# A change to a kernel

A Trainium2 kernel in raw Bass. Each change is traced through the code before it is run; then its result is given, and at the end why.

## The inputs

From the reference program:

~~~python
kernel_name = 'mk_adaln_d1_jaxref_r4_bd4b18'
~~~

The reference program's inputs, by name, type and shape:

~~~text
L0_attn_x: float32 [8, 1024, 256]
L0_attn_A: float32 [256, 256]
L0_attn_B: float32 [256, 256]
L0_attn_C: float32 [256, 256]
L0_attn_gamma: float32 [256]
L0_attn_beta: float32 [256]
L0_ffn_wf: float32 [256, 256]
L0_ffn_uf: float32 [256, 256]
L0_ffn_bf: float32 [256]
L0_ffn_wi: float32 [256, 256]
L0_ffn_ui: float32 [256, 256]
L0_ffn_bi: float32 [256]
L0_ffn_wc: float32 [256, 256]
L0_ffn_uc: float32 [256, 256]
L0_ffn_bc: float32 [256]
L0_ffn_wo: float32 [256, 256]
L0_ffn_uo: float32 [256, 256]
L0_ffn_bo: float32 [256]
L0_ffn_in_c: float32 [256]
L0_c: float32 [8, 256]
L0_wmod: float32 [256, 1536]
~~~

## The kernel

This version passes the check below. Parts that the changes do not touch are left out, as marked.

~~~python
import concourse.bass as bass
from concourse import mybir
from contextlib import ExitStack
class At:
    def __init__(self, i, c):
        self.i, self.c = i, c
    def lin(self, k, c0=0):
        c = k * self.c + c0
        return c if isinstance(self.i, int) else self.i * (2 * k) + c
    def half(self, k, back, c0=0):
        c = k * ((self.c - back) // 2) + c0
        return c if isinstance(self.i, int) else self.i * k + c
def adaln_kernel(nc, x, A, B, C, gamma, beta, wf, uf, bf, wi, ui, bi, wc, uc, bc, wo, uo, bo, in_c, cond, wmod, out):
# ... lines 14 to 19 left out
    P = 128
    NB, S, D = x.shape
    K = P // NB
    L = S // K
    H = D // P
    SKIP = 16
    PAIRS = L // 2
    SP0 = SKIP // 2
    RP1 = PAIRS - SP0
    W = 2 * D
# ... lines 30 to 34 left out
    LATE = ["wf", "wi", "wc", "uf", "ui", "uc", "wo", "uo"]
    FIRST = ["cond", "ca", "x0", "sa", "B", "x1", "x2", "wm1", "A", "x3", "wm2", "x4", "C", "x5"]
    LOADS = {3: ["bias"], 4: ["x6"], 5: ["x7", "wf"], 6: ["wi"], 7: ["wc"], 8: ["uf"], 9: ["ui"], 10: ["uc"],
             11: ["wo"], 12: ["uo"], 13: ["tabs"]}
    RAW = 12
    THREE = 8
    TB = 16
    NT = L // TB
    HT = TB // 2
    POS = TB * K
# ... lines 45 to 47 left out
    NU = NT * NB
    U0 = UNITS1 - RP1 - R1LAG
    LATE1 = {32: (0, 1), 33: (2, 3), 34: (4, 5), 35: (6, 7)}
    CSEQ = [(0, 0, 0, 7), (0, 0, 2, 7), (0, 1, 0, 8), (0, 0, 4, 8), (0, 0, 6, 8), (0, 1, 2, 9), (0, 1, 4, 10), (0, 1, 6, 11)]
    CSEQ += [(T, j, 2 * q, 8 * T + 4 + 4 * j + q) for T in range(1, NT) for j in range(2) for q in range(4)]
# ... lines 53 to 62 stand in the diff
    wmod_v = wmod.rearrange("(k p) n -> p k n", p=P)
    h_park = nc.dram_tensor("h_park", [L, P, D], f32, kind="Internal").ap()
    h_park_t = h_park.rearrange("t (b k) d -> b t k d", b=NB)
    rows_d = nc.dram_tensor("rows_d", [NB, 4, D], f32, kind="Internal").ap()
    ctx = ExitStack()
    with ctx:
        def sb(name, shape, dt=f32):
            return ctx.enter_context(nc.sbuf_tensor(name, shape, dt))
        def sem(name):
            return ctx.enter_context(nc.semaphore(name))
        ident = sb("ident", [P, P])
# ... lines 74 to 76 left out
        AT = sb("AT", [P, H, D])
        uoT = sb("uoT", [P, H, D])
        SPLIT = ["C", "wf", "wi", "wc", "uf", "ui", "uc", "wo"]
        whi = {n: sb(n + "T_hi", [P, H, D], f32r) for n in SPLIT}
        wlo = {n: sb(n + "T_lo", [P, H, D], f32r) for n in SPLIT}
# ... lines 82 to 91 left out
        state = sb("state", [P, PAIRS * W])
        hsh = sb("hsh", [P, 2, H, NB, HT, K], f32r)
        hsl = sb("hsl", [P, 2, H, NB, HT, K], f32r)
        hs = sb("hs", [P, H, NB, 4, K])
        hi = sb("hi", [P, 2, H, POS], f32r)
        lo = sb("lo", [P, 2, H, POS], f32r)
        wx = sb("wx", [P, NWX, W])
        xin = sb("xin", [P, 2, W])
# ... lines 100 to 104 left out
        cst = sb("cst", [P, H, POS])
        chi = sb("chi", [P, H, POS], f32r)
        clo = sb("clo", [P, H, POS], f32r)
        uvec = sb("uvec", [P, W])
        tA = sb("tA", [P, 2, W])
        tW = sb("tW", [P, 2, D])
# ... lines 111 to 128 left out
        again = sb("again", [1, 1], i32)
# ... lines 130 to 158 left out
        psR, psC, psT, psF, psI, psG, psW, psO = (bank(n) for n in (
            "psR", "psC", "psT", "psF", "psI", "psG", "psW", "psO"))
        BANK = {"B": psI, "A": psG, "C": psI}
# ... lines 162 to 215 left out
        s_tW = [sem(f"s_tW{i}") for i in range(2)]
        s_tG = [sem(f"s_tG{i}") for i in range(2)]
        s_h = [sem(f"s_hin{i}") for i in range(3)]
        s_r = sem("s_r")
        s_pre = sem("s_pre")
# ... lines 221 to 224 left out
        s_C = sem("s_C")
        s_z = sem("s_z")
# ... lines 227 to 245 left out
        s_lo = sem("s_lo")
# ... lines 247 to 249 left out
        s_g = sem("s_g")
# ... lines 251 to 255 left out
        s_U = sem("s_U")
        s_u = sem("s_u")
        s_W = sem("s_W")
        s_wx = sem("s_wx")
        s_ua = sem("s_ua")
        s_ot = sem("s_ot")
        s_ob = sem("s_ob")
# ... lines 263 to 268 stand in the diff
        s_oz = sem("s_oz")
        s_fin = sem("s_fin")
        s_out = sem("s_out")
        k_diff = sem("k_diff")
        k_sum = sem("k_sum")
        k_flag = sem("k_flag")
        s_apart = sem("s_apart")
        of_start = [*q_w.values(), *q_wm.values(), q_cond, q_bias, q_wT, q_whi, q_wlo, q_lT, q_lhi, q_llo, q_sig,
                    q_silu, q_scTp, q_scT, q_mod, q_tab, q_col, q_colt, q_rowT, q_cb, q_rows, q_sbc, q_wob, q_wobr, q_wobd, q_gb, q_shr, q_shc, q_bias0,
                    *a_x, *a_xp, a_stats, a_mv, a_ve, a_rstd, a_tmp, a_h, *a_park, *a_park3, a_T, a_hT,
                    a_hl, a_sc, a_B, a_xb, a_r, a_pre, a_tanh, a_end]
# ... lines 280 to 286 stand in the diff
            return list(zip(cuts, cuts[1:] + [end]))
        RUNS1 = ranges([*range(max(LOADS) + 2), *range(RP1, UNITS1)], UNITS1)
        def walk(eng, runs, unit):
# ... lines 290 to 305 left out
        def row(p, off=0, n=W):
            return state[:, bass.ds(p * W + off, n)]
        def xb_of(t, m):
            return state[:, (t // 2) * W + m * D + (t % 2) * P:(t // 2) * W + m * D + (t % 2 + 1) * P]
# ... lines 310 to 315 left out
        def tiles_of(n):
            b = n % NB
            return state[:, (n // NB) * HT * W:(n // NB + 1) * HT * W].rearrange("p (j b d) -> p j b d", j=2, b=NB)[:, :, b, :]
        def two(t):
            return t.rearrange("p (j d) -> p j d", j=2)
        def both(t):
            return t.rearrange("p (o d) -> p o d", o=1).broadcast_to([P, 2, D])
        def projected(T, j, b=None):
            return 1 + max(c for c, (t, i, first, _) in enumerate(CSEQ) if (t, i) == (T, j) and b in (None, first))
        def gb_of(o):
            i = o - LAST
            if i < 0:
# ... lines 328 to 338 stand in the diff
            eng.sem_inc(s_apart, 1)
        def rounds(eng, body, name):
            left = eng.alloc_register("rounds_" + name)
            eng.reg_mov(left, K)
            with eng.Fori(0, left) as r:
                body()
                eng.wait_ge(k_flag, 1)
                eng.reg_mov(left, eng.value_load(again[0:1, 0:1], min_val=0, max_val=K))
# ... lines 347 to 350 left out
        def _(sp):
            weights = dict(zip(("A", "B", "C", "wf", "wi", "wc", "uf", "ui", "uc", "wo", "uo"),
                               (A, B, C, wf, wi, wc, uf, ui, uc, wo, uo)))
            def load(what):
                if what == "cond":
                    sp.dma_start(cn, cond).then_inc(q_cond, 16)
                elif what == "ca":
                    sp.dma_start(wm[0][:, :, D:W], wmod_v[:, :, D:W]).then_inc(q_wm["ca"], 16)
                elif what == "sa":
                    sp.dma_start(wm[0][:, :, 0:D], wmod_v[:, :, 0:D]).then_inc(q_wm["sa"], 16)
                elif what in ("wm1", "wm2"):
                    j = int(what[2])
                    sp.dma_start(wm[j], wmod_v[:, :, j * W:(j + 1) * W]).then_inc(q_wm[what], 16)
                elif what[0] == "x":
# ... lines 365 to 368 left out
                    sp.dma_start(tile1(i), x_v[:, (SP0 + i) * W:(SP0 + i + 1) * W]).then_inc(done, 16)
                elif what == "bias":
                    for dst, src in ((bias[:, 0, :], bf), (bias[:, 1, :], bi), (bias[:, 2, :], bc), (c0[:, :], in_c)):
                        sp.dma_start(dst, src.rearrange("(m p) -> p m", p=P),
                                     allow_slow_non_contiguous=True).then_inc(q_bias, 16)
                    for dst, src in ((gamma_b, gamma), (beta_b, beta), (bo_b, bo)):
                        sp.dma_start(dst, src.rearrange("(o n) -> o n", o=1).broadcast_to([NB, D])).then_inc(q_bias, 16)
# ... lines 376 to 395 left out
            def steps(n, j):
                first = (n // NB) * TB + j * HT
                return slice(first, first + HT)
            def load_h(c):
                T, j, b, _ = CSEQ[c]
                if c >= 3:
                    sp.wait_ge(s_z, c - 2)
                for i in range(2):
                    sp.dma_start(hin[:, c % 3, i * D:(i + 1) * D],
                                 h_park_t[b + i, T * TB + j * HT:T * TB + (j + 1) * HT, :, :]).then_inc(s_h[c % 3], 16)
            def load_x(m):
                if m >= 2:
                    sp.wait_ge(s_x1, m - 1)
                for j in range(2):
                    sp.dma_start(xin[:, m % 2, j * D:(j + 1) * D],
                                 x_t[m % NB, steps(m, j), :, :]).then_inc(s_x[m % 2], 16)
                sp.dma_start(tA[:, m % 2, :],
                             rows_d[m % NB:m % NB + 1, 0:2, :].rearrange("o i d -> o (i d)").broadcast_to([P, W])
                             ).then_inc(s_tA[m % 2], 16)
            def load_w(n):
                if n == 0:
                    sp.wait_ge(q_wobd, 16)
                if n >= 2:
                    sp.wait_ge(s_wx, n - 1)
                sp.dma_start(tW[:, n % 2, :], rows_d[n % NB:n % NB + 1, 3, :].broadcast_to([P, D])).then_inc(s_tW[n % 2], 16)
            def load_g(o):
                if o >= 2:
                    sp.wait_ge(s_ob, o - 1)
                sp.dma_start(tG[:, o % 2, :], rows_d[o % NB:o % NB + 1, 2, :].broadcast_to([P, D])).then_inc(s_tG[o % 2], 16)
            def load_last():
                sp.wait_ge(s_z, len(CSEQ))
                sp.wait_ge(s_x1, NU)
                for i in range(3):
                    sp.dma_start(two(hin[:, i, :]), rows_d[2 * i:2 * i + 2, 2, :].rearrange("(o b) d -> o b d", o=1)
                                 .broadcast_to([P, 2, D])).then_inc(s_tL, 16)
                sp.dma_start(two(xin[:, 0, :]), rows_d[6:8, 2, :].rearrange("(o b) d -> o b d", o=1)
                             .broadcast_to([P, 2, D])).then_inc(s_tL, 16)
# ... lines 433 to 442 stand in the diff
            def unit2(u):
                if u == U0:
                    load_h(0)
# ... lines 446 to 451 left out
                for c, (_, _, _, at) in enumerate(CSEQ):
                    if c >= 5 and at == u + 2:
                        load_h(c)
                if has(u, ML + 1, NU - 2):
# ... lines 456 to 460 left out
                if has(u, XL, NU - 1):
                    load_w(u - XL + 1)
                if has(u, OL - 1, LAST):
                    load_g(u - OL + 1)
                if u == XL + NU - 1:
                    load_last()
                if has(u, OL, LAST):
                    store(u - OL)
                if u == OL:
                    clear(of_start)
            left = sp.alloc_register("rounds_sp")
            sp.reg_mov(left, K)
            with sp.Fori(0, left) as r:
# ... lines 474 to 479 left out
                    sp.wait_ge(a_park[i], 16 * ((PAIRS - THREE) // 2))
                sp.wait_ge(a_T, PAIRS)
                sp.wait_ge(a_tmp, 2 * PAIRS)
# ... lines 483 to 494 stand in the diff
                sp.wait_ge(s_out, 32 * NU)
                clear([s_out])
                sp.sem_inc(r_next, 1)
        @block.gpsimd
        def _(pool):
            pool.memset(ident[:, :], 0.0).then_inc(q_ident, 1)
            pool.wait_ge(q_ident, 1)
            pool.affine_select(out=ident[:, :], in_=ident[:, :], compare_op=ALU.not_equal, fill=1.0, base=0,
# ... lines 503 to 509 left out
            def tables(i):
                given = mods[:, 0:4:3, :]
                if i == 0:
                    pool.wait_ge(q_col, 2)
                    pool.tensor_scalar(signs[:, 0:2, :], given, 0.0, 2.0, ALU.is_ge, ALU.mult).then_inc(q_colt, 1)
                elif i == 1:
                    pool.wait_ge(q_colt, 1)
                    pool.tensor_scalar(signs[:, 0:2, :], signs[:, 0:2, :], -1.0, None, ALU.add).then_inc(q_colt, 1)
                elif i == 2:
                    pool.wait_ge(q_colt, 2)
                    pool.tensor_tensor(sizes[:, 0:2, :], signs[:, 0:2, :], given, ALU.mult).then_inc(q_colt, 1)
                elif i == 3:
                    pool.wait_ge(q_colt, 3)
                    pool.tensor_scalar(sizes[:, 0:2, :], sizes[:, 0:2, :], 0.25, None, ALU.max).then_inc(q_colt, 1)
                elif i == 4:
                    pool.wait_ge(q_colt, 4)
                    pool.tensor_tensor(sizes[:, 0, :], sizes[:, 0, :], signs[:, 0, :], ALU.mult).then_inc(q_colt, 1)
                    pool.tensor_tensor(rows[:, 2, :], sizes[:, 1, :], signs[:, 1, :], ALU.mult).then_inc(q_colt, 1)
                else:
                    pool.wait_ge(q_bias, 16 * 7)
                    pool.wait_ge(q_colt, 6)
                    pool.tensor_tensor(rows[:, i - 5, :], sizes[:, 0, :], (gamma_b, beta_b)[i - 5], ALU.mult).then_inc(q_colt, 1)
# ... lines 532 to 557 left out
            def unit2(u):
# ... lines 559 to 565 left out
                if norm:
                    pool.wait_ge(s_mvA, 2 * m + 2)
                    pool.tensor_tensor(veA[:, :], mvA[:, :, 1], epst[:, :], ALU.add).then_inc(s_veA, 1)
# ... lines 569 to 573 left out
                    pool.tensor_tensor(nmA[:, :], ngA[:, :], rstdA[:, :], ALU.mult).then_inc(s_nA, 1)
                if has(o, 0, LAST):
                    pool.wait_ge(s_ot, o + 1)
                    pool.wait_ge(s_tG[o % 2], 16 * (o // 2 + 1))
                    t = two(wx[:, o % NWX, :])
                    pool.tensor_tensor(t, t, both(gb_of(o)), ALU.mult).then_inc(s_ob, 1)
                if norm:
                    pool.wait_ge(s_zn, 2 * m + 2)
                    pool.tensor_tensor(two(zn[:, :]), two(zn[:, :]), both(tA[:, m % 2, 0:D]), ALU.mult).then_inc(s_zg, 1)
                if has(u, U0, PAIRS - U0) and u != ML:
                    if o >= 0:
                        pool.wait_ge(s_fin, o + 1)
                    elif norm:
                        pool.wait_ge(s_x1, m + 1)
                    low(u)
                if has(o + 1, 0, LAST):
                    if o >= 0:
                        pool.wait_ge(s_fin, o + 1)
                    pool.wait_ge(s_wx, o + 2)
                    pool.wait_ge(s_u, (o + 1) // NB + 1)
                    t = wx[:, (o + 1) % NWX, :]
                    pool.tensor_tensor(t, t, uvec[:, :], ALU.add).then_inc(s_ua, 1)
                if norm:
                    pool.wait_ge(s_mvB, 2 * m + 2)
                    pool.tensor_tensor(veB[:, :], mvB[:, :, 1], epst[:, :], ALU.add).then_inc(s_veB, 1)
                    pool.wait_ge(s_veB, m + 1)
                    pool.wait_ge(s_xn, 2 * m)
                    pool.tensor_tensor(rstdB[:, :], veB[:, :], mhalf[:, :], ALU.pow).then_inc(s_rB, 1)
                    pool.wait_ge(s_rB, m + 1)
                    pool.wait_ge(s_ngB, m + 1)
                    pool.tensor_tensor(nmB[:, :], ngB[:, :], rstdB[:, :], ALU.mult).then_inc(s_nB, 1)
# ... lines 605 to 610 stand in the diff
                    pool.wait_ge(s_ot, LAST + TANHS.index(o) + 1)
# ... lines 612 to 617 stand in the diff
                    unit2(u)
                last_outputs()
            rounds(pool, body, "pool")
        @block.scalar
        def _(act):
# ... lines 623 to 625 left out
            def weight(name):
                act.wait_ge(q_wT, EARLY.index(name) + 1)
                src = BANK[name][:, :].rearrange("p (k d) -> p k d", k=H)
                dst = whi[name] if name in whi else AT
                act.activation(dst[:, :, :], src, ACT.Copy).then_inc(q_whi, 1)
            def late(i):
                act.wait_ge(q_lT, i + 1)
                dst = whi[LATE[i]] if LATE[i] in whi else uoT
                act.activation(dst[:, :, :], LBANK[i % 2][:, :].rearrange("p (k d) -> p k d", k=H), ACT.Copy).then_inc(q_lhi, 1)
# ... lines 635 to 637 left out
            def tanhs(v, tt):
                for m in range(H):
                    act.wait_ge(a_pre, v.lin(4, -4 * R1LAG + 2 * tt + m + 1))
                    act.activation(hs[:, m, :, tt, :], by_chunk(pre[:, m * P:(m + 1) * P]), ACT.Tanh).then_inc(a_tanh, 1)
            def unit1(v, ref):
# ... lines 643 to 667 left out
                if has(ref, 1, PAIRS):
                    act.wait_ge(a_rstd, v.lin(1))
                    for tt in range(2):
                        act.wait_ge(a_tmp, v.lin(2, tt - 1))
                        h = htok(ref - 1)[:, tt * D:(tt + 1) * D]
                        act.activation(h, h, ACT.Copy, scale=rstd[:, tt:tt + 1]).then_inc(a_sc, 1)
                if ref == 3:
                    act.wait_ge(q_mod, 3)
                    act.activation(mods[:, 0:2, :], psF[0:NB, :].rearrange("b (i d) -> b i d", i=2), ACT.Copy).then_inc(q_col, 1)
# ... lines 677 to 680 left out
            def step(t):
                if t >= 4:
                    act.wait_ge(s_hsl, (t - 4) // 2 + 1)
                if t < 2 * XL:
                    for m in range(H):
                        act.wait_ge(s_pre, 2 * t + m + 1)
                        act.activation(hs[:, m, :, t % 4, :], by_chunk(pre[:, m * P:(m + 1) * P]), ACT.Tanh).then_inc(s_tanh, 1)
                else:
                    act.wait_ge(s_pre, 2 * t + 2)
                    act.activation(hs[:, :, :, t % 4, :], by_half(pre[:, :]), ACT.Tanh).then_inc(s_tanh, H)
            def high(p):
                act.wait_ge(s_tanh, 4 * p + 4)
                if p >= 8:
                    act.wait_ge(s_C, projected(p // 8 - 1, p // 4 % 2))
                j, t = p // 4 % 2, p % 4 * 2
                act.activation(pair_of(hsh[:, j], t), pair_of(hs, 2 * p % 4), ACT.Copy).then_inc(s_hsh, 1)
            def normal(dst, m, nm, rstd, done):
                for j in range(2):
                    act.activation(dst[:, j * D:(j + 1) * D], tiles_of(m)[:, j, :], ACT.Identity, bias=nm[:, j:j + 1],
# ... lines 700 to 704 left out
            def ng_of(m):
                act.wait_ge(s_mvB, 2 * m + 2)
                act.wait_ge(s_nB, m)
                act.activation(ngB[:, :], mvB[:, :, 0], ACT.Copy, scale=-1.0).then_inc(s_ngB, 1)
            def hi_of(n):
# ... lines 710 to 719 stand in the diff
                m, n, o = u - ML, u - XL, u - OL
                if u == ML + 1:
                    ng_of(0)
# ... lines 723 to 727 left out
                if has(m - 1, 1, NU - 1):
                    xn_of(m - 1)
                if has(n - 1, 0, NU) and (n - 1) % NB < NB - 1:
                    act.wait_ge(s_c, n)
                    act.activation(chi[:, :, :], cst[:, :, :], ACT.Copy).then_inc(s_chi, 1)
                if has(o, 0, LAST):
                    act.wait_ge(s_ua, o + 1)
                    act.activation(wx[:, o % NWX, :], wx[:, o % NWX, :], ACT.Tanh).then_inc(s_ot, 1)
# ... lines 736 to 738 left out
                if has(m, 0, NU):
                    act.wait_ge(s_mvA, 2 * m + 2)
                    act.wait_ge(s_nA, m)
                    act.activation(ngA[:, :], mvA[:, :, 0], ACT.Copy, scale=-1.0).then_inc(s_ngA, 1)
# ... lines 743 to 747 left out
                if u == ML:
                    for i, src in enumerate((psW[0:NB, :], psI[0:NB, 0:D])):
                        act.wait_ge(q_gb, 3 + i)
                        act.activation(shr[:, 2 * i:2 * i + 2 - i, :], src.rearrange("b (i d) -> b i d", d=D), ACT.Copy).then_inc(q_shr, 1)
                if has(n + 1, 1, NU - 1):
# ... lines 753 to 755 left out
                if has(n, NB, LAST) and n % NB == 0:
                    g = n // NB - 1
                    act.wait_ge(s_U, g + 1)
                    act.wait_ge(s_ua, NB * g)
                    act.activation(uvec[:, :], psO[:, :], ACT.Copy).then_inc(s_u, 1)
                if has(n, 0, NU):
# ... lines 762 to 765 left out
                    for i, (dst, src, fn, s) in enumerate(((psF[:, :], psF, ACT.Sigmoid, s_f), (psI[:, :], psI, ACT.Sigmoid, s_i),
                                                           (gg[:, :, :].rearrange("p m n -> p (m n)"), psG, ACT.Tanh, s_g))):
                        act.wait_ge(s_gate[i], n + 1)
                        for m_ in range(H):
                            act.activation(dst[:, m_ * POS:(m_ + 1) * POS], src[:, m_ * POS:(m_ + 1) * POS], fn,
# ... lines 771 to 789 stand in the diff
                for u in range(U0, UNITS2):
                    unit2(u)
                last_outputs()
            rounds(act, body, "act")
        @block.vector
        def _(dve):
# ... lines 796 to 798 left out
            def prepare():
                dve.wait_ge(q_sig, 1)
                dve.tensor_tensor(csig, cn, csig, ALU.mult).then_inc(q_silu, 1)
                dve.wait_ge(q_scTp, 1)
                dve.tensor_copy(scE, psR[:, 0:H * NB].rearrange("p (k b o) -> p k b o", k=H, o=1)
                                .broadcast_to([P, H, NB, K])).then_inc(q_scT, 1)
                dve.tensor_copy(scT, psR[:, 0:H * NB].rearrange("p (k b) -> p k b", k=H)).then_inc(q_scT, 1)
# ... lines 806 to 809 left out
                dve.tensor_scalar(ca1, psC[:, D:W], 1.0, None, ALU.add).then_inc(q_tab, 1)
                dve.wait_ge(q_tab, 1)
            def weight_low(i, name):
                dve.wait_ge(q_whi, EARLY.index(name) + 1)
                dve.tensor_tensor(wlo[name][:, :, :], BANK[name][:, :].rearrange("p (k d) -> p k d", k=H),
                                  whi[name][:, :, :].bitcast(f32), ALU.subtract).then_inc(q_wlo, 1)
            def split_tables():
# ... lines 817 to 823 left out
                dve.tensor_tensor(sbT_lo[:, :, :], sbT[:, :, :], sbT_hi[:, :, :].bitcast(f32), ALU.subtract).then_inc(q_sbc, 1)
# ... lines 825 to 838 left out
            def unit1(v, ref):
                rec, norm, ahead = has(ref, R1LAG, RP1), has(ref, 1, PAIRS), ref >= RP1 + R1LAG
                p = ref - RP1 - R1LAG
                src, dst = tile1(ref - 1), htok(ref - 1)
# ... lines 843 to 862 left out
                if norm:
# ... lines 864 to 874 left out
                    if 3 <= pair < THREE + 2:
                        last = max(p for p in range(min(pair, THREE)) if p % 3 == (pair % 3 if pair < THREE else pair % 2))
# ... lines 877 to 952 left out
            def unit2(u):
# ... lines 954 to 965 left out
                elif has(n - 1, 0, NU):
                    dve.wait_ge(s_i, 2 * n)
                    dve.wait_ge(s_g, 2 * n)
                    i2 = psI[:, :].rearrange("p (m n) -> p m n", m=H)
                    dve.tensor_tensor(i2, i2, gg[:, :, :], ALU.mult).then_inc(s_ig, 1)
                    dve.wait_ge(s_fc, n)
                    dve.wait_ge(s_ig, n)
                    if (n - 1) % NB == 0:
                        dve.wait_ge(s_U, (n - 1) // NB)
                    else:
                        dve.wait_ge(s_chi, n_chi(n - 2))
                    dve.tensor_tensor(cst[:, :, :], i2, gf[:, :, :], ALU.add).then_inc(s_c, 1)
                if has(m, 1, NU - 1) and m % NB:
# ... lines 979 to 981 left out
                elif here:
                    projected_tiles(here[0])
                if has(m, 1, NU - 1) and m % NB == 0:
                    mean_var(m)
                if has(n - 1, 0, NU) and (n - 1) % NB < NB - 1:
                    dve.wait_ge(s_chi, n_chi(n - 1))
                    dve.tensor_tensor(clo[:, :, :], cst[:, :, :], chi[:, :, :].bitcast(f32), ALU.subtract).then_inc(s_clo, 1)
# ... lines 989 to 998 left out
                if u == ML + 1:
                    dve.wait_ge(q_gb, 1)
                    dve.tensor_tensor(rows[:, 3, :], psG[0:NB, 0:D], bo_b, ALU.add).then_inc(q_wobr, 1)
# ... lines 1002 to 1010 stand in the diff
                                      bias[:, :, :].rearrange("p n (m o) -> p n m o", o=1).broadcast_to([P, 3, H, NB]),
                                      ALU.add).then_inc(q_bias0, 1)
                if has(m, 1, NU - 1):
                    scaled_rows(m)
                if has(o, 0, LAST):
                    dve.wait_ge(s_ob, o + 1)
                    dve.tensor_tensor(tiles_of(o), two(wx[:, o % NWX, :]), tiles_of(o), ALU.add).then_inc(s_fin, 1)
                if has(m, 1, NU - 1):
                    row_stats(m)
                if has(n, 0, NU):
                    dve.wait_ge(s_f, 2 * n + 2)
                    prev = cst[:, :, :]
# ... lines 1023 to 1031 stand in the diff
                    dve.wait_ge(k_diff, 1)
                    near = hs[:, 0, 0:4, :, :].rearrange("p b t k -> p (b t k)")
                    dve.tensor_scalar(near, pre[:, :], -TOL, None, ALU.is_ge).then_inc(k_diff, 1)
                    dve.wait_ge(k_diff, 2)
                    dve.scalar_tensor_tensor(pre[:, :], pre[:, :], TOL, near, ALU.is_le, ALU.mult).then_inc(k_diff, 1)
                    dve.wait_ge(k_diff, 3)
                    dve.reduce_sum(cnt[:, :], pre[:, :], AX.X).then_inc(k_diff, 1)
                if u == PAIRS + 9:
                    dve.wait_ge(k_sum, 1)
                    dve.tensor_scalar(miss[:, :], psT[0:1, 0:1], P * D - 0.5, float(K), ALU.is_lt, ALU.mult).then_inc(k_diff, 1)
                    dve.wait_ge(k_diff, 5)
                    dve.tensor_copy(again[:, :], miss[:, :]).then_inc(k_flag, 1)
            def last_state():
                for m in range(H):
                    dve.wait_ge(s_i, 2 * NU - 1 + m)
                    dve.wait_ge(s_g, 2 * NU - 1 + m)
                    i2 = psI[:, m * POS:(m + 1) * POS]
                    dve.tensor_tensor(i2, i2, gg[:, m, :], ALU.mult).then_inc(s_ig, 1)
                    dve.wait_ge(s_fc, NU)
                    dve.wait_ge(s_ig, NU + m)
                    dve.wait_ge(s_chi, n_chi(NU - 2))
                    dve.tensor_tensor(cst[:, m, :], i2, gf[:, m, :], ALU.add).then_inc(s_cl, 1)
            def last_outputs():
# ... lines 1055 to 1071 stand in the diff
                walk(dve, RUNS1, unit1)
                dve.wait_ge(a_xb, PAIRS)
                for u in range(U0, UNITS2):
                    unit2(u)
# ... lines 1076 to 1078 left out
        def _(pe):
            pe.wait_ge(q_ident, 7)
            def table(what, ps, first):
                pe.wait_ge(q_wm[what], 16)
                for k in range(H):
                    last = pe.matmul(ps, scE[:, k, :, :].rearrange("p b n -> p (b n)"), wm[0][:, k, first:first + D],
                                     start=(k == 0), stop=(k == H - 1))
                last.then_inc(q_mod, 1)
            def batch_rows(j):
                pe.wait_ge(q_wm[f"wm{j}"], 16)
                pe.wait_ge(q_scT, 2)
                for k in range(H):
                    last = pe.matmul((psF, psR)[j - 1][0:NB, :], scT[:, k, :], wm[j][:, k, :], start=(k == 0), stop=(k == H - 1))
                last.then_inc(q_mod, 1)
            def batch_columns():
                pe.wait_ge(q_col, 2)
                pe.wait_ge(q_whi, 2)
                for i in range(2):
                    for m in range(H):
                        at = (i * H + m) * NB
                        last = pe.transpose(psG[:, at:at + NB], mods[:, 2 - i, m * P:(m + 1) * P], ident[0:NB, 0:NB])
                last.then_inc(q_rowT, 1)
            def transposes(bank, name):
                pe.wait_ge(q_w[name], 16)
                for k in range(H):
                    for m in range(H):
                        ins = pe.transpose(bank[:, k * D + m * P:k * D + (m + 1) * P],
                                           raw[name][:, m, k * P:(k + 1) * P], ident[:, :])
# ... lines 1107 to 1122 left out
            def prepare():
                pe.wait_ge(q_silu, 1)
                for k in range(H):
                    last = pe.transpose(psR[:, k * NB:(k + 1) * NB], csig[:, k * P:(k + 1) * P], ident[0:NB, 0:NB])
# ... lines 1127 to 1142 left out
            def unit1(v, ref):
# ... lines 1144 to 1155 left out
                def times_b(back, first, end):
# ... lines 1157 to 1166 left out
                    for n in range(first, end):
                        m, k = n // (3 * H), n // 3 % H
                        w, h = ((whi, hmT_hi), (whi, hmT_lo), (wlo, hmT_hi))[n % 3]
                        ps = (psW, psO)[(ref - back) % 2]
                        last = pe.matmul(ps[:, m * 2 * P:(m + 1) * 2 * P], w["B"][:, k, m * P:(m + 1) * P],
# ... lines 1172 to 1181 left out
                if has(ref, 2, PAIRS):
# ... lines 1183 to 1185 left out
                    for tt in range(2):
                        pe.wait_ge(a_h, v.lin(2, tt - 3))
                        for m in range(H):
                            last = pe.transpose((psT, psC)[ref % 2][:, m * 2 * P + tt * P:m * 2 * P + (tt + 1) * P],
# ... lines 1190 to 1202 left out
            def step(t):
                separate = t < 2 * XL
                for k in range(H):
# ... lines 1206 to 1209 left out
                    for m in range(H):
                        if separate and k == 0 and m == 1 and t > 0:
                            pe.wait_ge(s_pre, 2 * t)
                        ps = (psR, psF)[m][:, 0:P] if separate else psR[:, m * P:(m + 1) * P]
                        ins = pe.matmul(ps, AT[:, k, m * P:(m + 1) * P], hs[:, k, :, (t - 1) % 4, :],
                                        start=(k == 0 and (separate or m == 0)),
                                        stop=(k == H - 1 and (separate or m == H - 1)), skip_group_check=True)
# ... lines 1217 to 1220 left out
            def project(c, first=0, end=2):
                T, j, b, _ = CSEQ[c]
# ... lines 1223 to 1227 left out
                if c >= 2:
                    pe.wait_ge(s_z, c - 1)
                ps = (psC, psO)[c % 2]
                if c % 2 and c >= 15:
                    pe.wait_ge(s_u, (c - 15) // 8 + 1)
                for i in range(first, end):
                    n = 0
                    for k in range(H):
# ... lines 1236 to 1242 stand in the diff
                n = 0
                for m in range(H):
                    for k in range(H):
                        for w, xx in ((whi, xhi), (whi, xlo), (wlo, xhi)):
                            n += 1
                            last = pe.matmul(ps[:, at + m * columns:at + (m + 1) * columns],
                                             w[name][:, k, m * P:(m + 1) * P], xx[:, k, :],
                                             start=(start and n == 1), stop=(stop and n == 6 * H), skip_group_check=True)
                return last
            def gate_x(n, i):
                if n == 0 and i == 0:
                    pe.wait_ge(s_pre, 4 * XL)
# ... lines 1255 to 1257 left out
                    pe.wait_ge(q_bias0, 1)
                if i == 0:
                    pe.wait_ge(s_hi, 2 * n + 2)
# ... lines 1261 to 1267 stand in the diff
                if i == 0:
                    pe.wait_ge(s_chi, n_chi(n - 1))
                    pe.wait_ge(s_clo, n_chi(n - 1))
                split3((psF, psI, psG)[i], ("uf", "ui", "uc")[i], chi[:, :, :], clo[:, :, :], False, True).then_inc(s_gate[i], 1)
            def tokens(m):
                pe.wait_ge(s_xn, 2 * m + 2)
                if m > 0:
                    pe.wait_ge(s_hi, 2 * m)
                    pe.wait_ge(s_lo, 2 * m)
                for k in range(H):
                    for j in range(2):
                        last = pe.transpose(psT[:, k * POS + j * P:k * POS + (j + 1) * P],
# ... lines 1280 to 1300 stand in the diff
                pe.wait_ge(s_z, min(8 * g + 14, 8 * NT))
# ... lines 1302 to 1308 stand in the diff
                pe.wait_ge(q_llo, len(LATE) - 1)
                pe.wait_ge(q_sbc, 5)
                pe.wait_ge(a_xb, PAIRS)
                n = 0
                for k in range(H):
                    for s, w in ((sbT_hi, whi), (sbT_hi, wlo), (sbT_lo, whi)):
                        n += 1
                        last = pe.matmul(psG[0:NB, 0:D], s[:, k, :], w["wo"][:, k, :], start=(n == 1), stop=(n == 3 * H))
                last.then_inc(q_gb, 1)
            def shift_row(i):
                ps = (psW[0:NB, 0:D], psW[0:NB, D:W], psI[0:NB, 0:D])[i]
                n = 0
                for name, shi, slo in ((("wf", "wi", "wc")[i], sbT_hi, sbT_lo), (("uf", "ui", "uc")[i], c0z_hi, c0z_lo)):
                    for k in range(H):
                        for w, few in ((whi, shi), (whi, slo), (wlo, shi)):
                            n += 1
                            last = pe.matmul(ps, few[:, k, :], w[name][:, k, :], start=(n == 1), stop=(n == 12))
                last.then_inc(q_gb, 1)
            def shift_columns():
                pe.wait_ge(q_shr, 2)
                for i in range(3):
                    for m in range(H):
                        at = D + (i * H + m) * NB
                        last = pe.transpose(psI[:, at:at + NB], shr[:, i, m * P:(m + 1) * P], ident[0:NB, 0:NB])
                last.then_inc(q_shc, 1)
            def unit2(u):
                n = u - XL
                x, rec = has(n, 0, NU), has(u, U0, PAIRS - U0)
                here = [c for c in range(len(CSEQ)) if CSEQ[c][3] == u]
# ... lines 1338 to 1344 left out
                elif here:
# ... lines 1346 to 1361 left out
                if x:
                    gate_x(n, 1)
                if has(n, 0, NU - 1):
# ... lines 1365 to 1392 stand in the diff
                for u in range(U0, UNITS2):
                    unit2(u)
                last_outputs()
# ... lines 1396 to 1415 left out
~~~

## The check

Each version is built for the chip and then run in the instruction-level simulator with its race detector on. The run must end, and the outputs must be finite and agree with the reference within bounds. A version can fail by a data race, a semaphore race, a deadlock, NaN or inf, wrong values, a read of memory that it has not written, or a refusal by the build. The simulator fills memory that was never written with NaN and refuses most reads of bytes that still belong to an earlier tile.

## Change 1, to the kernel above

~~~diff
--- before.py
+++ after.py
@@ -53,10 +53,10 @@
     UNITS2 = NU + XL + 1
     NWX = 11
     LAST = NU - NB
-    ON_POOL = (LAST, LAST + 2, NU - 1)
+    ON_POOL = (LAST, LAST + 2)
     HELD = NU - 4
-    TANHS = (LAST + 1, LAST, LAST + 3, LAST + 2, *range(HELD, NU))
-    STORES = (LAST + 1, LAST, LAST + 3, LAST + 4, LAST + 2, LAST + 5, LAST + 6, LAST + 7)
+    ON_DVE = (LAST + 1, LAST + 3, HELD, HELD + 1, HELD + 2)
+    TANHS = (LAST + 1, LAST + 3, LAST, HELD, LAST + 2, HELD + 1, HELD + 2)
     x_v = x.rearrange("b (k t) d -> (b k) (t d)", k=K)
     x_t = x.rearrange("b (k t) d -> b t k d", k=K)
     out_t = out.rearrange("b (k t) d -> b t k d", k=K)
@@ -263,6 +263,7 @@
         s_cl = sem("s_cl")
         s_Ul = sem("s_Ul")
         s_uz = sem("s_uz")
+        s_up = sem("s_up")
         s_ub = sem("s_ub")
         s_fp = sem("s_fp")
         s_tL = sem("s_tL")
@@ -280,7 +281,7 @@
         of_middle = [*s_x, *s_tA, *s_tW, *s_h, s_r, s_pre, s_tanh, s_hsh, s_hsl, s_skip, s_C, s_z, s_stA, s_mvA, s_veA, s_rA, s_ngA, s_nA,
                      s_zn, s_xg, s_zg, s_x1, s_stB, s_mvB, s_veB, s_rB, s_ngB, s_nB, s_xn, s_T, s_hi, s_lo, *s_gate,
                      s_f, s_i, s_g, s_fc, s_ig, s_c, s_chi, s_clo, k_diff, k_sum]
-        of_end = [s_U, s_u, s_W, s_wx, s_ua, s_ot, s_ob, s_cl, s_Ul, s_uz, s_ub, s_oz, s_tL, s_fin, s_fp, *s_tG, k_flag, s_apart]
+        of_end = [s_U, s_u, s_W, s_wx, s_ua, s_ot, s_ob, s_cl, s_Ul, s_uz, s_up, s_ub, s_oz, s_tL, s_fin, s_fp, *s_tG, k_flag, s_apart]
         r_over = sem("r_over")
         r_next = sem("r_next")
         def ranges(cuts, end):
@@ -328,11 +329,20 @@
                 return tG[:, o % 2, :]
             return hin[:, i // 2, i % 2 * D:(i % 2 + 1) * D] if i < 6 else xin[:, 0, (i - 6) * D:(i - 5) * D]
         def sum_of(o):
-            return wx[:, o % NWX, :] if o < HELD else (psC, psR, psO, psW)[o - HELD][:, :]
+            return wx[:, o % NWX, :] if o < HELD else (psC, psO, psW, psR)[o - HELD][:, :]
         def tanh_of(o):
             if o < LAST or o in ON_POOL:
                 return wx[:, o % NWX, :]
             return {LAST + 1: psF, LAST + 3: psI}[o][:, :] if o < HELD else sum_of(o)
+        def split_of(n, few, state_of):
+            if n < NU - 2:
+                return few[:, n % 2, :, :]
+            i = (n - NU + 2) * H * POS
+            return state_of[:, 0].rearrange("p m b t k -> p (m b t k)")[:, i:i + H * POS].rearrange("p (k n) -> p k n", k=H)
+        def hi_at(n):
+            return split_of(n, hi, hsh)
+        def lo_at(n):
+            return split_of(n, lo, hsl)
         def n_chi(n):
             return n - n // NB + 1
         def apart(eng):
@@ -433,10 +443,8 @@
             def store(o):
                 if o < LAST:
                     sp.wait_ge(s_fin, o + 1)
-                elif o in ON_POOL:
-                    sp.wait_ge(s_fp, ON_POOL.index(o) + 1)
                 else:
-                    sp.wait_ge(s_fin, LAST + len([i for i in range(LAST, o + 1) if i not in ON_POOL]))
+                    sp.wait_ge(s_fin, LAST + ON_DVE.index(o) + 1)
                 for j in range(2):
                     sp.dma_start(out_t[o % NB, steps(o, j), :, :],
                                  tiles_of(o)[:, j, :]).then_inc(s_out, 16)
@@ -483,12 +491,14 @@
                 sp.wait_ge(q_rows, 16)
                 for u in range(U0, UNITS2):
                     unit2(u)
+                sp.wait_ge(k_flag, 1)
+                sp.reg_mov(left, sp.value_load(again[0:1, 0:1], min_val=0, max_val=K))
                 sp.wait_ge(s_Ul, 2)
                 clear(of_middle)
-                sp.wait_ge(k_flag, 1)
-                sp.reg_mov(left, sp.value_load(again[0:1, 0:1], min_val=0, max_val=K))
-                for o in STORES:
+                for o in ON_DVE:
                     store(o)
+                sp.wait_ge(s_fin, LAST + len(ON_DVE) + 1)
+                sp.dma_start(out_t[(NU - 1) % NB, steps(NU - 1, 0), :, :], tiles_of(NU - 1)[:, 0, :]).then_inc(s_out, 16)
                 sp.wait_ge(r_over, r * 4 + 4)
                 apart(sp)
                 clear(of_end)
@@ -605,6 +615,9 @@
                 if has(m, 1, NU - 2):
                     xg_of(m + 1)
             def last_outputs():
+                pool.wait_ge(s_u, NT + 1)
+                for o in ON_POOL:
+                    pool.tensor_tensor(sum_of(o), sum_of(o), uvec[:, :], ALU.add).then_inc(s_up, 1)
                 pool.wait_ge(s_tL, 16 * 4)
                 for i, o in enumerate(ON_POOL):
                     t = two(tanh_of(o))
@@ -612,6 +625,11 @@
                     pool.tensor_tensor(t, t, both(gb_of(o)), ALU.mult).then_inc(s_ob, 1)
                     pool.wait_ge(s_ob, LAST + i + 1)
                     pool.tensor_tensor(tiles_of(o), t, tiles_of(o), ALU.add).then_inc(s_fp, 1)
+                t = wx[:, (NU - 1) % NWX, D:W]
+                pool.wait_ge(s_ot, LAST + len(TANHS) + 1)
+                pool.tensor_tensor(t, t, gb_of(NU - 1), ALU.mult).then_inc(s_ob, 1)
+                pool.wait_ge(s_ob, LAST + len(ON_POOL) + 1)
+                pool.tensor_tensor(tiles_of(NU - 1)[:, 1, :], t, tiles_of(NU - 1)[:, 1, :], ALU.add).then_inc(s_fp, 1)
             def body():
                 walk(pool, RUNS1, unit1)
                 for u in range(U0, UNITS2):
@@ -710,10 +728,12 @@
                 act.wait_ge(s_T, n + 1)
                 if n == 0:
                     act.wait_ge(q_cb, 2)
-                if n >= 2:
+                if n >= NU - 2:
+                    act.wait_ge(s_C, len(CSEQ))
+                elif n >= 2:
                     act.wait_ge(s_W, n - 1)
                 for k in range(H):
-                    act.activation(hi[:, n % 2, k, :], psT[:, k * POS:(k + 1) * POS], ACT.Copy,
+                    act.activation(hi_at(n)[:, k, :], psT[:, k * POS:(k + 1) * POS], ACT.Copy,
                                    scale=cb1T[:, k, n % NB:n % NB + 1]).then_inc(s_hi, 1)
             def unit2(u):
                 rec = has(u, U0, PAIRS - U0)
@@ -771,19 +791,33 @@
                                            bias=biasT[:, i, m_, n % NB:n % NB + 1]).then_inc(s, 1)
                 if has(m, 1, NU - 1):
                     ng_of(m)
+            def last_steps(j):
+                return slice((NT - 1) * TB + j * HT, (NT - 1) * TB + (j + 1) * HT)
+            def store(i):
+                act.wait_ge(s_fp, i + 1)
+                for j in range(2):
+                    act.dma_start(out_t[ON_POOL[i] % NB, last_steps(j), :, :], tiles_of(ON_POOL[i])[:, j, :]).then_inc(s_out, 16)
             def last_outputs():
                 act.wait_ge(s_ua, LAST)
                 for j, src in enumerate((psF, psG)):
                     act.wait_ge(s_Ul, j + 1)
                     act.activation(uvec[:, j * D:(j + 1) * D], src[:, 0:D], ACT.Copy).then_inc(s_u, 1)
                 for i, o in enumerate(TANHS):
-                    if o < HELD:
-                        act.wait_ge(s_uz, i + 1)
-                        src = tanh_of(o)
+                    if o in ON_POOL:
+                        act.wait_ge(s_up, ON_POOL.index(o) + 1)
+                    elif o < HELD:
+                        act.wait_ge(s_uz, ON_DVE.index(o) + 1)
                     else:
                         act.wait_ge(s_ub, o - HELD + 1)
-                        src = sum_of(o)
-                    act.activation(tanh_of(o), src, ACT.Tanh).then_inc(s_ot, 1)
+                    act.activation(tanh_of(o), tanh_of(o), ACT.Tanh).then_inc(s_ot, 1)
+                    if o == HELD + 1:
+                        store(0)
+                act.wait_ge(s_ub, 4)
+                act.activation(wx[:, (NU - 1) % NWX, D:W], psR[:, D:W], ACT.Tanh).then_inc(s_ot, 1)
+                act.activation(psR[:, 0:D], psR[:, 0:D], ACT.Tanh).then_inc(s_ot, 1)
+                store(1)
+                act.wait_ge(s_fp, len(ON_POOL) + 1)
+                act.dma_start(out_t[(NU - 1) % NB, last_steps(1), :, :], tiles_of(NU - 1)[:, 1, :]).then_inc(s_out, 16)
             def body():
                 prepare()
                 walk(act, RUNS1, unit1)
@@ -1002,9 +1036,9 @@
                 if has(n + 1, 0, NU):
                     dve.wait_ge(s_hi, 2 * n + 4)
                     for k in range(H):
-                        dve.scalar_tensor_tensor(lo[:, (n + 1) % 2, k, :], psT[:, k * POS:(k + 1) * POS],
+                        dve.scalar_tensor_tensor(lo_at(n + 1)[:, k, :], psT[:, k * POS:(k + 1) * POS],
                                                  cb1T[:, k, (n + 1) % NB:(n + 1) % NB + 1],
-                                                 hi[:, (n + 1) % 2, k, :].bitcast(f32), ALU.mult, ALU.subtract).then_inc(s_lo, 1)
+                                                 hi_at(n + 1)[:, k, :].bitcast(f32), ALU.mult, ALU.subtract).then_inc(s_lo, 1)
                 if u == XL - 1:
                     dve.wait_ge(q_shc, 1)
                     dve.tensor_tensor(biasT[:, :, :, :], psI[:, D:D + 3 * H * NB].rearrange("p (n m b) -> p n m b", n=3, m=H),
@@ -1023,9 +1057,19 @@
                     if n % NB == 0:
                         prev = c0[:, :].rearrange("p (m o) -> p m o", o=1).broadcast_to([P, H, POS])
                     dve.tensor_tensor(gf[:, :, :], psF[:, :].rearrange("p (m n) -> p m n", m=H), prev, ALU.mult).then_inc(s_fc, 1)
-                    dve.wait_ge(s_W, n + 1)
-                    dve.wait_ge(s_tW[n % 2], 16 * (n // 2 + 1))
-                    dve.tensor_tensor(two(sum_of(n)), two(sum_of(n) if n >= HELD else psW[:, :]), both(tW[:, n % 2, :]), ALU.add).then_inc(s_wx, 1)
+                    if n < HELD:
+                        dve.wait_ge(s_W, n + 1)
+                        dve.wait_ge(s_tW[n % 2], 16 * (n // 2 + 1))
+                        dve.tensor_tensor(two(sum_of(n)), two(psW[:, :]), both(tW[:, n % 2, :]), ALU.add).then_inc(s_wx, 1)
+                    elif n < NU - 1:
+                        if n == HELD:
+                            dve.wait_ge(s_z, len(CSEQ))
+                        elif n == HELD + 1:
+                            dve.wait_ge(s_u, NT - 1)
+                        else:
+                            dve.wait_ge(s_wx, HELD)
+                        dve.wait_ge(s_tW[n % 2], 16 * (n // 2 + 1))
+                        dve.tensor_copy(two(sum_of(n)), both(tW[:, n % 2, :])).then_inc(s_wx, 1)
                 if u == PAIRS + 8:
                     dve.wait_ge(s_hsl, PAIRS)
                     dve.tensor_tensor(by_half(pre[:, :]), hs[:, :, :, (L - 1) % 4, :], by_half(h_end[:, :]), ALU.subtract).then_inc(k_diff, 1)
@@ -1055,17 +1099,22 @@
                 for j in range(2):
                     dve.wait_ge(s_u, NT + j)
                     half = slice(j * D, (j + 1) * D)
-                    for o in TANHS[0:4]:
+                    for o in ON_DVE[0:2]:
                         last = dve.tensor_tensor(tanh_of(o)[:, half], uvec[:, half], sum_of(o)[:, half], ALU.add)
                         if j:
                             last.then_inc(s_uz, 1)
                 dve.wait_ge(s_tL, 16 * 4)
-                for i, o in enumerate(o for o in range(LAST, NU) if o not in ON_POOL):
+                for i, o in enumerate(ON_DVE):
                     t = two(tanh_of(o))
                     dve.wait_ge(s_ot, LAST + TANHS.index(o) + 1)
                     dve.tensor_tensor(t, t, both(gb_of(o)), ALU.mult).then_inc(s_oz, 1)
                     dve.wait_ge(s_oz, i + 1)
                     dve.tensor_tensor(tiles_of(o), t, tiles_of(o), ALU.add).then_inc(s_fin, 1)
+                t = psR[:, 0:D]
+                dve.wait_ge(s_ot, LAST + len(TANHS) + 2)
+                dve.tensor_tensor(t, t, gb_of(NU - 1), ALU.mult).then_inc(s_oz, 1)
+                dve.wait_ge(s_oz, len(ON_DVE) + 1)
+                dve.tensor_tensor(tiles_of(NU - 1)[:, 0, :], t, tiles_of(NU - 1)[:, 0, :], ALU.add).then_inc(s_fin, 1)
             def body():
                 prepare()
                 dve.tensor_copy(hs[:, :, :, 1, :], by_half(h_skip[:, :])).then_inc(a_end, 1)
@@ -1236,7 +1285,7 @@
                         for h, w in ((hsh, whi), (hsh, wlo), (hsl, whi)):
                             n += 1
                             last = pe.matmul(ps[:, i * D:(i + 1) * D], h[:, j, k, b + i, :, :].rearrange("p t k -> p (t k)"), w["C"][:, k, :],
-                                             start=(n == 1), stop=(n == 3 * H))
+                                             start=(n == 1 and i == 0), stop=(n == 3 * H), skip_group_check=True)
                 if end == 2:
                     last.then_inc(s_C, 1)
             def split3(ps, name, xhi, xlo, start, stop, at=0, columns=POS):
@@ -1261,7 +1310,7 @@
                     pe.wait_ge(s_lo, 2 * n + 2)
                 if n > 0:
                     pe.wait_ge((s_fc, s_c, s_g)[i], (n, n, 2 * n)[i])
-                last = split3((psF, psI, psG)[i], ("wf", "wi", "wc")[i], hi[:, n % 2, :, :], lo[:, n % 2, :, :], True, n % NB == 0)
+                last = split3((psF, psI, psG)[i], ("wf", "wi", "wc")[i], hi_at(n), lo_at(n), True, n % NB == 0)
                 if n % NB == 0:
                     last.then_inc(s_gate[i], 1)
             def gate_c(n, i):
@@ -1280,21 +1329,21 @@
                                             xn2[:, j * D + k * P:j * D + (k + 1) * P], ident[:, :])
                 last.then_inc(s_T, 1)
             def times_wo(n):
-                if n > 0:
-                    pe.wait_ge(s_wx, n)
-                ps = psW
-                if n >= HELD:
+                if n < HELD:
+                    if n > 0:
+                        pe.wait_ge(s_wx, n)
+                    ps = psW
+                else:
+                    if n < NU - 1:
+                        pe.wait_ge(s_wx, n + 1)
                     ps = sum_of(n)
-                    pe.wait_ge(s_z, len(CSEQ))
-                    pe.wait_ge(s_pre, 2 * L)
-                    pe.wait_ge(s_u, NT - 1)
                 for j in range(2):
                     c = 0
                     for k in range(H):
-                        for h, w in ((hi, whi), (hi, wlo), (lo, whi)):
+                        for h, w in ((hi_at(n), whi), (hi_at(n), wlo), (lo_at(n), whi)):
                             c += 1
-                            last = pe.matmul(ps[:, j * D:(j + 1) * D], h[:, n % 2, k, j * P:(j + 1) * P], w["wo"][:, k, :],
-                                             start=(c == 1 and j == 0), stop=(c == 3 * H), skip_group_check=True)
+                            last = pe.matmul(ps[:, j * D:(j + 1) * D], h[:, k, j * P:(j + 1) * P], w["wo"][:, k, :],
+                                             start=(n < HELD and c == 1 and j == 0), stop=(c == 3 * H), skip_group_check=True)
                 last.then_inc(s_W, 1)
             def times_uo(g):
                 pe.wait_ge(s_c, NB * (g + 1))
@@ -1302,7 +1351,7 @@
                 for j in range(2):
                     for k in range(H):
                         last = pe.matmul(psO[:, j * D:(j + 1) * D], cst[:, k, j * P:(j + 1) * P], uoT[:, k, :],
-                                         start=(k == 0), stop=(k == H - 1))
+                                         start=(k == 0 and j == 0), stop=(k == H - 1), skip_group_check=True)
                 last.then_inc(s_U, 1)
             def shift_wo():
                 pe.wait_ge(q_lhi, len(LATE))
@@ -1365,28 +1414,43 @@
                     tokens(n + 1)
                 if has(n, NB, NU - NB) and n % NB == 0:
                     times_uo(n // NB - 1)
-                if x:
+                if x and n < HELD:
                     times_wo(n)
+                if n == NU - 1:
+                    pe.wait_ge(s_pre, 2 * L)
+                    pe.wait_ge(s_tW[n % 2], 16 * (n // 2 + 1))
                 if u == PAIRS + 9:
                     pe.wait_ge(k_diff, 4)
                     pe.matmul(psT[0:1, 0:1], cnt[:, :], ones[:, :], start=True, stop=True).then_inc(k_sum, 1)
                 if x and n % NB:
                     for i in range(3):
                         gate_c(n, i)
+            def add_u(o):
+                for j in range(2):
+                    if o == HELD:
+                        pe.wait_ge(s_u, NT + j)
+                    last = pe.matmul(sum_of(o)[:, j * D:(j + 1) * D], ident[:, :], uvec[:, j * D:(j + 1) * D],
+                                     start=False, stop=True, skip_group_check=True)
+                last.then_inc(s_ub, 1)
             def last_outputs():
-                for j, dst in enumerate((psF, psG)):
-                    for k in range(H):
-                        pe.wait_ge(s_cl, k + 1)
-                        last = pe.matmul(dst[:, 0:D], cst[:, k, j * P:(j + 1) * P], uoT[:, k, :], start=(k == 0), stop=(k == H - 1))
-                    last.then_inc(s_Ul, 1)
-                pe.wait_ge(s_wx, NU)
+                times_wo(HELD)
+                for k in range(H):
+                    pe.wait_ge(s_cl, k + 1)
+                    for j, dst in enumerate((psF, psG)):
+                        last = pe.matmul(dst[:, 0:D], cst[:, k, j * P:(j + 1) * P], uoT[:, k, :],
+                                         start=(k == 0), stop=(k == H - 1), skip_group_check=True)
+                        if k == H - 1:
+                            last.then_inc(s_Ul, 1)
+                times_wo(HELD + 1)
+                add_u(HELD)
+                times_wo(HELD + 2)
+                add_u(HELD + 1)
                 for j in range(2):
-                    pe.wait_ge(s_u, NT + j)
-                    for o in range(HELD, NU):
-                        last = pe.matmul(sum_of(o)[:, j * D:(j + 1) * D], ident[:, :], uvec[:, j * D:(j + 1) * D],
-                                         start=False, stop=True, skip_group_check=True)
-                        if j:
-                            last.then_inc(s_ub, 1)
+                    pe.matmul(psR[:, j * D:(j + 1) * D], ident[:, :], tW[:, (NU - 1) % 2, :], start=(j == 0), stop=False,
+                              skip_group_check=True)
+                times_wo(NU - 1)
+                add_u(HELD + 2)
+                add_u(NU - 1)
             def body():
                 prepare()
                 walk(pe, RUNS1, unit1)
~~~

### Trace

1. Hunks in order.
- Constants: ON_POOL drops to two tiles, ON_DVE has five, TANHS has seven, STORES goes.
- s_up is new and joins of_end.
- sum_of maps HELD..NU-1 to psC, psO, psW, psR; hi_at/lo_at send n = NU-2 and NU-1 into hsh[:,0]/hsl[:,0].
- SP: store waits, k_flag moved before the clear, half store of tile NU-1.
- Pool: adds uvec to two wx tiles, finishes half 1 of tile NU-1.
- ACT: hi_of guard, new tanh order, own stores.
- DVE: lo target, tW seeds copied into PSUM for HELD..NU-2, half 0 of tile NU-1.
- PE: project and times_uo start flags, times_wo(n>=HELD) deferred, add_u, loops over j and k swapped for psF/psG.

2. Sizes. P=128, NB=8, K=16, POS=256. The row layouts (psW[:, D:W], k blocks of D and of POS in one bank) give D=256, W=512, H=2. NT is kept symbolic (the printed input shape gives NT=4); the numbers below take NT=2 as an example, which gives NU=16, LAST=8, HELD=12, len(CSEQ)=16.

3. Does hsh[:,0] hold two split tiles? It has 2\*8\*8\*16 = 2048 elements; each tile takes H\*POS=512, at 0 and 512. Its last reader is a projection with j=0. ACT waits `s_C >= len(CSEQ)`, and DVE writes lo only after `s_hi >= 2*n + 4`, so Pool's earlier hsl writes come first through PE and ACT. Bytes and order both hold.

4. Are slots of hi reused too soon? n=12 waits s_W>=11 (times_wo(10) done) and n=13 waits s_W>=12 (times_wo(11) done). Tiles 12 and 13 then remain in slots 0 and 1 until the deferred products; 14 and 15 go elsewhere.

5. Do the start=False products add to the seeds? The Trainium skill's PSUM page says VectorE writes leave the written bits alone and a matmul adds only where a bit is set. psC: project now starts only at i=0, so i=1 finds clear bits, overwrites and sets them without clearing half 0. All 512 columns end set. psO: last writer is project or times_uo, each with one start at the first half. psW: times_wo(11) sets both halves. psR gets an identity product with start at j=0, then plain additions. The seeds survive, and that explains the altered flags.

6. Are the seeds written into free banks? n=12: `s_z >= len(CSEQ)` frees psC and psO from the projections. n=13: `s_u >= NT-1` adds the ACT copy out of psO. n=14: s_wx>=12 follows DVE's own read of psW for n=11, which followed s_W>=12. psR: PE waits `s_pre >= 2*L`. PE then waits s_wx 13, 14, 15, which DVE reaches at n=12, 13, 14. Nothing printed still waits for s_wx=NU; load_w(15) needs only 14.

7. Clear of of_middle after s_Ul=2. PE reads tW slot 1 later, but the s_tW wait sits in unit2 at n=NU-1, ahead of last_outputs. s_hi and s_lo were waited for in gate_x. Deferred times_wo waits only for s_wx, which is in of_end. SP's k_flag wait precedes the clear. No late middle wait is visible.

8. Tail counts. s_ot: 8 + seven TANHS = 15, then half 1 makes 16 (Pool waits 8+7+1) and half 0 makes 17 (DVE waits 8+7+2). s_out: SP 5\*32+16, ACT 2\*32+16, together 256 = the last eight tiles at 32 each. s_fp reaches 3; ACT waits 1, 2, 3. ON_DVE and TANHS agree in order: 9, 11, 12, 13, 14. s_ub: four add_u calls, ACT waits 1, 2, 3, 4. No cycle appears: Pool needs tanh 8, which needs s_up, which needs s_u=NT+1, which needs only s_Ul.

9. Operands. Pool touches wx, uvec, hin and xin only, never PSUM. wx slot 15%11=4 was last used by tile 4, finished in units before s_cl, and PE's s_ub=4 follows s_cl. DVE's products take one PSUM input each. The two halves of tiles_of(15) are disjoint.

10. Swapped loops. Old: all of psF (s_cl>=1, then s_cl>=2), and psG only afterwards. New: `for k in range(H): pe.wait_ge(s_cl, k + 1)` and then both psF and psG. So the first write of psG[:,0:D], with start, now follows s_cl>=1 only. What does s_cl=1 prove about psG's reader? last_state at m=0 waits `s_i, 2 * NU - 1 + m` and `s_g, 2 * NU - 1 + m`, that is 31 and 31. ACT reads psG in two instructions for n=15: m_=0 reads columns 0:256 (s_g=31), m_=1 reads columns 256:512 (s_g=32). At s_cl=1 only the first is known to be finished. s_g>=32 is waited for at m=1, before s_cl=2.

11. Does another line order that second read before PE? PE's earlier waits include those of gate_x and gate_c (`s_g` there only at 2\*n), s_wx>=13 for times_wo(HELD), s_tW, s_pre and k_diff. The n=12 seed precedes tile 15's tanh. m=0's other waits (s_fc NU, s_ig, s_chi for tile NU-2) come from DVE or from earlier ACT work. None implies s_g=32.

12. Is it a conflict? The bytes differ: PE writes columns 0:256 and ACT reads 256:512. Both sit in bank psG, on all partitions. The PSUM page says two engines on one bank and quadrant collide even at disjoint columns, and asks for semaphores by bank. DVE's two operations between s_g=31 and s_cl=1 take several hundred nanoseconds, about as long as the second tanh, so overlap is likely rare in time; the order is nevertheless absent.

13. Is psI exposed likewise at m=0? s_g=31 comes after both psI reads on ACT's FIFO queue, so DVE's write to psI[:,0:POS] is covered. psG is the exception, because the removed order (psG only after s_cl=2) was what covered it.

14. Weighing. Values, counts, seeds and the clear all close. The one open place is the start matmul into psG at k=0, unordered with ACT's tanh of psG's upper half: a PSUM bank conflict by ordering. If only bytes or real overlap are compared, the version would pass, so the forecast is held with moderate confidence.

Verdict before the run: it fails with a data race (chance of passing: 42 in 100).

### Result

The version failed with a data race.

~~~text
PsumBankConflict: PSUM bank conflict (core 0): PE WRITE(psG) and the earlier Activation READ(psG) both use PSUM bank 5, partitions 0-31, and nothing orders them: the earlier instruction is Activation instruction #859 and engine PE is only synchronized with Activation instructions through #858.
Prior Instruction I-3817 : ACT Activation out=[dt.float32@gg_set+256:[[512, 128], [1, 256]]] in=[dt.float32@psG_set+256:[[512, 128], [1, 256]], dt.float32@biasT_set+47:[[48, 128], [1, 1]], 1, 0] func=ActivationFunctionType.Tanh  update:S[s_g]++1
Current Instruction I-11028 :  PE Matmult out=[dt.float32@psG_set:[[512, 128], [1, 256]]] in=[dt.float32@uoT_set:[[512, 128], [1, 256]], dt.float32@cst_set+128:[[512, 128], [1, 128]]] start_tensor_calc=True stop_tensor_calc=False tile_size=(128, 128) tile_position=(0, 0) 
~~~

## Trying a fix

Steps 10 to 12 found it: I-3817, Activation #859, is tile NU-1's second tanh, reading psG columns 256:512; I-11028 is PE's k=0 product into psG. PE knows Activation only through #858. It needs `s_g` at 2*NU before that product.

~~~diff
--- before.py
+++ after.py
@@ -1438,4 +1438,6 @@
                     pe.wait_ge(s_cl, k + 1)
                     for j, dst in enumerate((psF, psG)):
+                        if k == 0 and j == 1:
+                            pe.wait_ge(s_g, 2 * NU)
                         last = pe.matmul(dst[:, 0:D], cst[:, k, j * P:(j + 1) * P], uoT[:, k, :],
                                          start=(k == 0), stop=(k == H - 1), skip_group_check=True)
~~~

ACT raises `s_g` twice per tile, so 2 * NU means that its last gate tanh's read of psG is over. That tanh needs no later PE work, so no cycle forms. SP clears `s_g` only after `s_Ul` reaches 2, which follows the new wait on PE. The swapped loops stay. The remaining risk is a second fault in the deferred products, PSUM seeds or stores that this one hid; the counts in the trace close. Chance of passing: 80 in 100.

The patched version passed the check.

The run confirms that ordering PE's first psG product behind `s_g` at 2 * NU satisfies the check, which found no second fault behind it; the patched version was not run on a chip. It cures the fault. The swapped loops stay. Given up is the freedom to issue that psG product before the last tile's second gate tanh has finished. The psF product at k=0 stays ahead of the wait.

## Why change 1 failed

The rule that decides the case is the one on PSUM banks: accesses by two engines to one bank and quadrant need an order, even where their columns are disjoint. The check's message asks for it, and the PSUM page of the Trainium skill agrees.

Before the change, every psF product came first, so psG was written only after `s_cl` had reached 2, and that followed DVE's wait for `s_g` at 2 * NU.

On a chip an actual overlap raises `PSUM_COLLISION` and can corrupt data. Whether the two accesses overlap in time was not run.

The trace in hindsight. The forecast was right. Step 10 decided it, with step 12 adding the bank rule. Step 9 is false in "Pool touches wx, uvec, hin and xin only": its final adds also read and write `tiles_of(o)`, which is state; "never PSUM" holds. Step 8's "which needs only s_Ul" is also false: ACT first runs `act.wait_ge(s_ua, LAST)`, which Pool's earlier units satisfy, so still no cycle arises.

Step 12's timing was a guess. The skill's formulas give about (256+335)/1.2 = 493 ns for the tanh and roughly 800 ns for two DVE operations, so by these estimates the tanh would end before the second DVE operation does; neither was timed. Step 9's "finished in units before s_cl" rests on left-out lines.

The failing run settles step 14's doubt: the check asks for order by bank, not shared bytes. The passing run of the patched version supports the closed steps on seeds, counts and clears.

To carry over. When loops over PSUM banks and semaphore steps are swapped, recheck for each bank which earlier accesses by other engines the weaker first wait proves finished, counting accesses to the bank's other columns too.
